# A change to a kernel

A Trainium2 kernel in raw Bass. Each change is traced through the code before it is run; then its result is given, and at the end why.

## The inputs

From the reference program:

~~~python
kernel_name = 'mk_dlrm_tower_d1_rec_r8_2a03e6'
~~~

The reference program's inputs, by name, type and shape:

~~~text
r_dense_features: float32 [2048, 128]
ids: int32 [2048, 26]
tbl_0: float32 [1000, 128]
tbl_1: float32 [1000, 128]
tbl_2: float32 [125000, 128]
tbl_3: float32 [1000, 128]
tbl_4: float32 [12500, 128]
tbl_5: float32 [1250, 128]
tbl_6: float32 [1000, 128]
tbl_7: float32 [12500, 128]
tbl_8: float32 [1000, 128]
tbl_9: float32 [1000, 128]
tbl_10: float32 [1250, 128]
tbl_11: float32 [1250, 128]
tbl_12: float32 [1000, 128]
tbl_13: float32 [1000, 128]
tbl_14: float32 [1250, 128]
tbl_15: float32 [1000, 128]
tbl_16: float32 [1250, 128]
tbl_17: float32 [1000, 128]
tbl_18: float32 [1000, 128]
tbl_19: float32 [1250, 128]
tbl_20: float32 [1250, 128]
tbl_21: float32 [12500, 128]
tbl_22: float32 [1250, 128]
tbl_23: float32 [1000, 128]
tbl_24: float32 [12500, 128]
tbl_25: float32 [1000, 128]
W_top1: float32 [479, 512]
b_top1: float32 [512]
W_top2: float32 [512, 256]
b_top2: float32 [256]
W_top3: float32 [256, 1]
~~~

## The kernel

This version passes the check below.

~~~python
import concourse.bass as bass
from concourse import mybir
from contextlib import ExitStack
NUM_HOT = 12
def dlrm_tower(nc, ids, dense, tables, ident, hot_ids, hot_tables, hot_rows, w1, b1, w2, b2, w3, out):
    fp32 = mybir.dt.float32
    fp32r = mybir.dt.float32r
    i16 = mybir.dt.int16
    i32 = mybir.dt.int32
    ALU = mybir.AluOpType
    ACT = mybir.ActivationFunctionType
    P = 128
    TILES = ids.shape[1]
    TURNS = TILES // 2
    NC = len(tables)
    NH = len(hot_tables)
    NR = NC + 1
    NF = NR + NH
    D = dense.shape[2]
    NJ = NF - 1
    HALF_K = 16
    SB = 2 * P
    HP_ROWS, HC = hot_rows.shape
    SLOTS = 4
    AHEAD = 4
    N1, N2 = w1.shape[1], w2.shape[1]
    C1, C2 = N1 // P, N2 // P
    PIECES, FILL = pair_pieces(NF)
    ZC = len(FILL)
    ZP = max(FILL)
    MOVED = 16 * len(PIECES)
    RELUS = C1 + C2
    GROUPS = [list(range(g, min(g + 4, NR))) for g in range(0, NR, 4)]
    NG = len(GROUPS)
    IDS_A = SLOTS
    HOT = [[f, f + 1] for f in range(0, NH - 2, 2)] + [[NH - 2], [NH - 1]]
    assert NG == 4 and len(HOT) == 7 and C1 == 4 and C2 == 2
    TILE0 = [("hot", 0), ("hot", 1), ("rows", 0, 0), ("hot", 2), ("rows", 0, 1), ("rows", 0, 2), ("hot", 3),
             ("rows", 0, 3), ("hot", 4), ("hot", 5), ("hot", 6)]
    TILE1 = [("rows", 1, g) for g in range(NG)]
    UNITS = TILE0 + TILE1
    U = len(UNITS)
    BANKS = 3
    assert U % BANKS == 0
    STEPS = (TILE0[:7] + [("round_pairs",)] + TILE0[7:] + [("layer", "1a"), ("gram", 0)] + TILE1[:1]
             + [("layer", "1b")] + TILE1[1:3] + [("dense",)] + TILE1[3:] + [("layer", "2"), ("gram", 1), ("layer", "3")])
    ctx = ExitStack()
    with ctx:
        def sb(name, shape, dt=fp32):
            return ctx.enter_context(nc.sbuf_tensor(name, shape, dt))
        def sem(name):
            return ctx.enter_context(nc.semaphore(name))
        base = nc.sbuf_base
        lows = sb("lows", [P, NH * HC * D + (ZC + 1) * N1])
        hot_raw = lows[:, 0:NH * HC * D].rearrange("p (f c d) -> p f c d", f=NH, c=HC)
        w1_raw = lows[:, NH * HC * D:].rearrange("p (c n) -> p c n", n=N1)
        at = (base + 31) // 32 * 32
        hot_lo = nc.alloc_sbuf_tensor_at("hot_lo", [P, NH, HC, D], fp32r, offset=at)
        w1_lo = nc.alloc_sbuf_tensor_at("w1_lo", [P, ZC + 1, N1], fp32r, offset=at + NH * HC * D * 4)
        idx = sb("idx", [P, TILES, NC], i32)
        rows = sb("rows", [P, NR, D])
        feats = sb("feats", [D, 2, P, NF])
        dense_hi = sb("dense_hi", [D, SB], fp32r)
        dense_lo = sb("dense_lo", [D, SB], fp32r)
        gram = sb("gram", [P, NJ * P])
        pairs = sb("pairs", [P, ZC, SB])
        pairs_lo = pairs[:, :, :].bitcast(fp32r)
        pairs_hi = sb("pairs_hi", [P, ZC, SB], fp32r)
        h1 = sb("h1", [P, C1, SB])
        h2 = h1[:, 0:C2, :]
        ident_sb = sb("ident_sb", [P, P])
        w1_hi = sb("w1_hi", [P, ZC + 1, N1], fp32r)
        w2_sb = sb("w2_sb", [P, C1, N2])
        w3_sb = sb("w3_sb", [P, C2])
        b1_sb = sb("b1_sb", [P, C1])
        b2_sb = sb("b2_sb", [P, C2])
        hot_hi = sb("hot_hi", [P, NH, HC, D], fp32r)
        onehot = [sb(f"onehot{n}", [P, HC, SB], fp32r) for n in range(SLOTS)]
        hot_rows_sb = sb("hot_rows_sb", [P, HC])
        ids_b = sb("ids_b", [P, NH, SB], i16)
        y = gram[64:65, 0:TURNS * SB]
        psum = ctx.enter_context(nc.psum_tensor("psum", [P, 8, 512], fp32))
        FP, ROWS_P, GP, HP = (0, 1, 2), 3, (4, 5), (6, 7)
        LAST = (HP[0], FP[0], HP[1], FP[1])
        idx_in = sem("idx_in")
        dense_in = [sem(f"dense_in{t}") for t in range(2)]
        gathered = [[sem(f"gathered{t}_{g}") for g in range(NG)] for t in range(2)]
        gathered_last = [[sem(f"gathered_last{t}_{g}") for g in range(NG)] for t in range(2)]
        raw_in = [sem(f"raw_in{f}") for f in range(NH)]
        ids_in = [sem(f"ids_in{n}") for n in range(2)]
        hot_rows_in = sem("hot_rows_in")
        ident_in = sem("ident_in")
        weights_in = sem("weights_in")
        raw_w1_in = sem("raw_w1_in")
        w1_rounded = sem("w1_rounded")
        w1_split = sem("w1_split")
        zeroed = sem("zeroed")
        pairs_rounded = sem("pairs_rounded")
        pairs_split = sem("pairs_split")
        dense_rounded = sem("dense_rounded")
        dense_split = sem("dense_split")
        hot_rounded = sem("hot_rounded")
        hot_split = sem("hot_split")
        row_numbers = sem("row_numbers")
        compared = sem("compared")
        hot_done = sem("hot_done")
        rows_done = sem("rows_done")
        feats_out = sem("feats_out")
        gram_done = [sem(f"gram_done{h}") for h in range(2)]
        gram_out = [sem(f"gram_out{h}") for h in range(2)]
        pairs_in = [sem(f"pairs_in{t}") for t in range(2)]
        mlp_a = sem("mlp_a")
        mlp_b = sem("mlp_b")
        relu_out = sem("relu_out")
        y_out = sem("y_out")
        stored = sem("stored")
        block = ctx.enter_context(nc.Block())
        def place(*unit):
            n = UNITS.index(unit)
            return n, FP[n % BANKS]
        def wait_feats(eng, s, *unit):
            eng.wait_ge(feats_out, U * s + place(*unit)[0] + 1)
        def wait_rows(eng, s, t, g):
            eng.wait_ge(rows_done, 2 * NG * s + NG * t + g + 1)
        def wait_rows_free(eng, s, t, g):
            if t == 1:
                wait_rows(eng, s, 0, g)
            elif s > 0:
                wait_rows(eng, s - 1, 1, g)
        def wait_gathered(eng, s, t, g):
            eng.wait_ge(gathered[t][g], 16 * (sum(f > 0 for f in GROUPS[g]) - 1) * (s + 1))
        def copy_gram(eng, copy, h, s, t, first):
            dst = gram[0:NJ, :].rearrange("i (j q h k) -> i j q h k", j=NJ, q=4, h=2)
            if t == 1:
                eng.wait_ge(pairs_in[0], MOVED * (s + 1))
            elif not first:
                eng.wait_ge(pairs_in[1], MOVED * s)
            eng.wait_ge(gram_done[h], 2 * s + t + 1)
            for q in range(4):
                copy(dst[:, :, q, h, :],
                     psum[32 * q:32 * q + NJ, GP[h], 0:HALF_K * NJ].rearrange(
                         "i (k j) -> i j k", j=NJ)).then_inc(gram_out[h], 1)
        def move_pairs(eng, t, pieces):
            for c, p0, n, j0, w in pieces:
                eng.dma_start(pairs[p0:p0 + n * w, c, t * P:(t + 1) * P],
                              gram[0:n, (j0 - 1) * P:(j0 - 1 + w) * P].rearrange(
                                  "i (j b) -> i j b", j=w)).then_inc(pairs_in[t], 16)
        LAST_HERE = PIECES[0::2]
        LAST_ACT = PIECES[1::2]
        @block.sync
        def _(sp):
            def load_ids(s, part):
                a, b = ((0, IDS_A), (IDS_A, NH))[part]
                if s > 0:
                    sp.wait_ge(compared, NH * (s - 1) + b)
                sp.dma_start(ids_b[:, a:b, :].rearrange("p f b -> p (f b)"),
                             hot_ids[s:s + 1, a * SB:b * SB].to_broadcast([P, (b - a) * SB])).then_inc(
                                 ids_in[part], 16)
            def load_dense(s, t):
                wait_rows_free(sp, s, t, 0)
                sp.dma_start(rows[:, 0, :], dense[2 * s + t, :, :]).then_inc(dense_in[t], 16)
            def wait_gram(s, t):
                if s == 0 and t == 0:
                    sp.wait_ge(zeroed, 1)
                elif t == 0:
                    sp.wait_ge(mlp_b, 2 * s - 1)
                for h in range(2):
                    sp.wait_ge(gram_out[h], 4 * (2 * s + t + 1))
            def load_table(f):
                src = hot_tables[f].rearrange("(p c) d -> p c d", c=HC)
                for a, b in ((0, 112), (112, HP_ROWS)):
                    sp.dma_start(hot_raw[a:b, f, :, :], src[a:b, :, :]).then_inc(raw_in[f], 16)
            sp.dma_start(hot_rows_sb[0:HP_ROWS, :], hot_rows).then_inc(hot_rows_in, 16)
            sp.dma_start(idx[:, :, :], ids).then_inc(idx_in, 16)
            sp.dma_start(ident_sb[:, :], ident).then_inc(ident_in, 16)
            load_ids(0, 0)
            load_table(0)
            load_table(1)
            load_table(2)
            load_dense(0, 0)
            load_table(3)
            load_ids(0, 1)
            for f in range(4, NH):
                load_table(f)
            sp.dma_start(w1_raw, w1.rearrange("(c p) n -> p c n", p=P)).then_inc(raw_w1_in, 16)
            sp.dma_start(w2_sb[:, :, :], w2.rearrange("(c p) n -> p c n", p=P)).then_inc(weights_in, 16)
            sp.dma_start(w3_sb[:, :], w3).then_inc(weights_in, 16)
            sp.dma_start(b1_sb[:, :], b1).then_inc(weights_in, 16)
            sp.dma_start(b2_sb[:, :], b2).then_inc(weights_in, 16)
            for s in range(TURNS):
                load_dense(s, 1)
                if s + 1 < TURNS:
                    load_ids(s + 1, 0)
                wait_gram(s, 0)
                move_pairs(sp, 0, PIECES)
                if s + 1 < TURNS:
                    load_ids(s + 1, 1)
                    load_dense(s + 1, 0)
                wait_gram(s, 1)
                move_pairs(sp, 1, PIECES if s + 1 < TURNS else LAST_HERE)
            sp.wait_ge(y_out, TURNS)
            sp.dma_start(out, y).then_inc(stored, 16)
            sp.wait_ge(stored, 16)
        @block.gpsimd
        def _(pool):
            def wait_landed(s, t, g):
                if g > 0:
                    wait_gathered(pool, s, t, g - 1)
                elif t == 0:
                    wait_gathered(pool, s - 1, 1, NG - 1)
            pool.wait_ge(idx_in, 16)
            for s in range(TURNS):
                for t in range(2):
                    for g, features in enumerate(GROUPS):
                        wait_rows_free(pool, s, t, g)
                        if s > 0:
                            wait_landed(s, t, g)
                        if s > 0 and t == 0 and g == 1:
                            pool.wait_ge(gram_done[1], 2 * s)
                        for f in features:
                            if f > 0:
                                pool.indirect_dma_start(
                                    out=rows[:, f, :], out_offset=None, in_=tables[f - 1],
                                    in_offset=bass.IndirectOffsetOnAxis(ap=idx[:, 2 * s + t, f - 1:f], axis=0),
                                ).then_inc((gathered_last if f == features[-1] else gathered)[t][g], 16)
        @block.vector
        def _(dve):
            def copy(o, x):
                return nc.vector.tensor_copy(o, x)
            def rest(f):
                dve.wait_ge(hot_rounded, f + 1)
                nc.vector.tensor_tensor(hot_lo[0:HP_ROWS, f, :, :].rearrange("p c d -> p (c d)"),
                                        hot_raw[0:HP_ROWS, f, :, :].rearrange("p c d -> p (c d)"),
                                        hot_hi[0:HP_ROWS, f, :, :].rearrange("p c d -> p (c d)").bitcast(fp32),
                                        ALU.subtract).then_inc(hot_split, 1)
            def compare(s, f, first):
                if f == 0 or f == IDS_A:
                    dve.wait_ge(ids_in[f // IDS_A], 16 * (s + 1))
                if f >= SLOTS:
                    dve.wait_ge(hot_done, NH * s + f - SLOTS + 1)
                elif not first:
                    dve.wait_ge(hot_done, NH * (s - 1) + (NH - 1 - (NH - 1 - f) % SLOTS) + 1)
                nc.vector.tensor_tensor(
                    onehot[f % SLOTS][0:HP_ROWS, :, :],
                    ids_b[0:HP_ROWS, f:f + 1, :].to_broadcast([HP_ROWS, HC, SB]),
                    psum[0:HP_ROWS, ROWS_P, 0:HC].rearrange("p (c o) -> p c o", o=1).to_broadcast(
                        [HP_ROWS, HC, SB]),
                    ALU.is_equal).then_inc(compared, 1)
            def rest_of_pairs(s):
                dve.wait_ge(pairs_rounded, s + 1)
                nc.vector.tensor_tensor(pairs_lo[0:ZP, :, :].rearrange("p c b -> p (c b)"),
                                        pairs[0:ZP, :, :].rearrange("p c b -> p (c b)"),
                                        pairs_hi[0:ZP, :, :].rearrange("p c b -> p (c b)").bitcast(fp32),
                                        ALU.subtract).then_inc(pairs_split, 1)
            def rest_of_dense(s):
                dve.wait_ge(dense_rounded, s + 1)
                nc.vector.tensor_tensor(dense_lo[:, :],
                                        feats[:, :, :, 0].rearrange("d t n -> d (t n)"),
                                        dense_hi[:, :].bitcast(fp32),
                                        ALU.subtract).then_inc(dense_split, 1)
            def turn(s, first, last):
                for f in range(SLOTS, NH):
                    compare(s, f, first)
                    if first:
                        rest(f)
                if first:
                    dve.wait_ge(w1_rounded, 1)
                    nc.vector.tensor_tensor(w1_lo[:, :, :].rearrange("p c n -> p (c n)"),
                                            w1_raw.rearrange("p c n -> p (c n)"),
                                            w1_hi[:, :, :].rearrange("p c n -> p (c n)").bitcast(fp32),
                                            ALU.subtract).then_inc(w1_split, 1)
                else:
                    rest_of_pairs(s - 1)
                if not last:
                    compare(s + 1, 0, False)
                copy_gram(dve, copy, 1, s, 0, first)
                if not last:
                    compare(s + 1, 1, False)
                    compare(s + 1, 2, False)
                rest_of_dense(s)
                if not last:
                    compare(s + 1, 3, False)
                copy_gram(dve, copy, 1, s, 1, first)
            nc.vector.memset(pairs[:, :, :], 0.0).then_inc(zeroed, 1)
            dve.wait_ge(row_numbers, 1)
            for f in range(SLOTS):
                compare(0, f, True)
                rest(f)
            turn(0, True, False)
            with dve.Fori(1, TURNS - 1) as s:
                turn(s, False, False)
            turn(TURNS - 1, False, True)
            rest_of_pairs(TURNS - 1)
        @block.scalar
        def _(act):
            def copy(o, x):
                return nc.scalar.activation(o, x, ACT.Copy)
            def round_hot(f):
                act.wait_ge(raw_in[f], 32)
                copy(hot_hi[0:HP_ROWS, f, :, :].rearrange("p c d -> p (c d)"),
                     hot_raw[0:HP_ROWS, f, :, :].rearrange("p c d -> p (c d)")).then_inc(hot_rounded, 1)
            def round_w1():
                act.wait_ge(raw_w1_in, 16)
                copy(w1_hi[:, :, :].rearrange("p c n -> p (c n)"),
                     w1_raw.rearrange("p c n -> p (c n)")).then_inc(w1_rounded, 1)
            def round_pairs(s):
                for t in range(2):
                    act.wait_ge(pairs_in[t], MOVED * (s + 1))
                copy(pairs_hi[0:ZP, :, :].rearrange("p c b -> p (c b)"),
                     pairs[0:ZP, :, :].rearrange("p c b -> p (c b)")).then_inc(pairs_rounded, 1)
            def copy_hot(s, u):
                n, bank = place("hot", u)
                a, w = HOT[u][0], len(HOT[u])
                act.wait_ge(hot_done, NH * s + a + w)
                copy(feats[:, :, :, NR + a:NR + a + w].rearrange("d t n f -> d (t n) f"),
                     psum[:, bank, 0:w * SB].rearrange("d (f n) -> d n f", f=w)).then_inc(feats_out, 1)
            def copy_rows(s, t, g, first):
                n, bank = place("rows", t, g)
                w = len(GROUPS[g])
                wait_rows(act, s, t, g)
                if g == 0 and not first:
                    act.wait_ge(dense_split, s)
                copy(feats[:, t, :, 4 * g:4 * g + w],
                     psum[:, bank, 0:w * P].rearrange("d (f n) -> d n f", f=w)).then_inc(feats_out, 1)
            def round_dense(s):
                for t in range(2):
                    wait_feats(act, s, "rows", t, 0)
                copy(dense_hi[:, :], feats[:, :, :, 0].rearrange("d t n -> d (t n)")).then_inc(dense_rounded, 1)
            def relu(dst, bias, bank, chunks):
                for n, c in enumerate(chunks):
                    nc.scalar.activation(dst[:, c, :], psum[:, bank, n * SB:(n + 1) * SB], ACT.Relu,
                                         bias=bias[:, c:c + 1]).then_inc(relu_out, 1)
            def last_layer1(s):
                for c in range(C1):
                    act.wait_ge((mlp_a, mlp_b)[c // 2], 2 * s + 1)
                    nc.scalar.activation(h1[:, c, :], psum[:, LAST[c], 0:SB], ACT.Relu,
                                         bias=b1_sb[:, c:c + 1]).then_inc(relu_out, 1)
            def layer1a(s):
                act.wait_ge(mlp_a, 2 * s + 1)
                relu(h1, b1_sb, HP[0], (0, 1))
            def layer1b(s):
                act.wait_ge(mlp_b, 2 * s + 1)
                relu(h1, b1_sb, HP[1], (2, 3))
            def layer2(s):
                act.wait_ge(mlp_a, 2 * s + 2)
                relu(h2, b2_sb, HP[0], (0, 1))
            def layer3(s):
                act.wait_ge(mlp_b, 2 * s + 2)
                copy(y[:, bass.ds(s * SB, SB)], psum[0:1, HP[1], 0:SB]).then_inc(y_out, 1)
            layers = {"1a": layer1a, "1b": layer1b, "2": layer2, "3": layer3}
            def turn(s, first):
                for kind, *n in STEPS:
                    if kind == "hot":
                        copy_hot(s, *n)
                        if first:
                            for f in (2 * n[0] + AHEAD, 2 * n[0] + AHEAD + 1):
                                if f < NH:
                                    round_hot(f)
                            if n[0] == len(HOT) - 1:
                                round_w1()
                    elif kind == "rows":
                        copy_rows(s, *n, first)
                    elif kind == "gram":
                        copy_gram(act, copy, 0, s, *n, first)
                    elif kind == "dense":
                        round_dense(s)
                    elif kind == "round_pairs" and not first:
                        round_pairs(s - 1)
                    elif kind == "layer" and not first:
                        layers[n[0]](s - 1)
            act.wait_ge(hot_rows_in, 16)
            copy(psum[0:HP_ROWS, ROWS_P, 0:HC], hot_rows_sb[0:HP_ROWS, :]).then_inc(row_numbers, 1)
            for f in range(AHEAD):
                round_hot(f)
            turn(0, True)
            act.wait_ge(weights_in, 16 * 4)
            with act.Fori(1, TURNS) as s:
                turn(s, False)
            for h in range(2):
                act.wait_ge(gram_out[h], 8 * TURNS)
            move_pairs(act, 1, LAST_ACT)
            round_pairs(TURNS - 1)
            last_layer1(TURNS - 1)
            layer2(TURNS - 1)
            layer3(TURNS - 1)
        @block.tensor
        def _(pe):
            def wait_bank(s, n):
                if not (isinstance(s, int) and U * s + n < BANKS):
                    pe.wait_ge(feats_out, U * s + n - BANKS + 1)
            def hot(s, u, first):
                n, bank = place("hot", u)
                wait_bank(s, n)
                for m, f in enumerate(HOT[u]):
                    pe.wait_ge(compared, NH * s + f + 1)
                    for part in (hot_hi, hot_lo):
                        if first:
                            pe.wait_ge(hot_rounded if part is hot_hi else hot_split, f + 1)
                        for c in range(HC):
                            mm = nc.tensor.matmul(psum[:, bank, m * SB:(m + 1) * SB],
                                                  part[0:HP_ROWS, f, c, :],
                                                  onehot[f % SLOTS][0:HP_ROWS, c, :],
                                                  start=(part is hot_hi and c == 0),
                                                  stop=(part is hot_lo and c == HC - 1))
                    mm.then_inc(hot_done, 1)
            def transposes(s, t, g):
                n, bank = place("rows", t, g)
                if g == 0:
                    pe.wait_ge(dense_in[t], 16 * (s + 1))
                wait_gathered(pe, s, t, g)
                pe.wait_ge(gathered_last[t][g], 16 * (s + 1))
                wait_bank(s, n)
                for m, f in enumerate(GROUPS[g]):
                    mm = nc.tensor.transpose(psum[:, bank, m * P:(m + 1) * P], rows[:, f, :], ident_sb[:, :])
                mm.then_inc(rows_done, 1)
            def grams(s, t, first):
                wait_feats(pe, s, *(TILE0, TILE1)[t][-1])
                for h in range(2):
                    if not (first and t == 0):
                        pe.wait_ge(gram_out[h], 4 * (2 * s + t))
                    for k in range(HALF_K):
                        for q in range(4):
                            n = 32 * q + HALF_K * h + k
                            mm = nc.tensor.matmul(psum[32 * q:32 * q + NJ, GP[h], k * NJ:(k + 1) * NJ],
                                                  feats[:, t, n, 0:NJ], feats[:, t, n, 1:NF],
                                                  start=True, stop=True)
                    mm.then_inc(gram_done[h], 1)
            def layer1_piece(o, c, n):
                z = (n - 1) % (ZC + 1)
                if n == 0:
                    rows_in, x_hi, x_lo = D, dense_hi[:, :], dense_lo[:, :]
                else:
                    rows_in, x_hi, x_lo = FILL[z], pairs_hi[0:FILL[z], z, :], pairs_lo[0:FILL[z], z, :]
                w_hi, w_lo = (w[0:rows_in, z, c * P:(c + 1) * P] for w in (w1_hi, w1_lo))
                nc.tensor.matmul(o, w_hi, x_hi, start=(n == 0), stop=False)
                nc.tensor.matmul(o, w_hi, x_lo, start=False, stop=False)
                return nc.tensor.matmul(o, w_lo, x_hi, start=False, stop=(n == ZC))
            def layer1(half, done):
                for c in (2 * half, 2 * half + 1):
                    for n in range(ZC + 1):
                        mm = layer1_piece(psum[:, HP[half], (c % 2) * SB:(c % 2 + 1) * SB], c, n)
                mm.then_inc(done, 1)
            def last_layer1(s):
                pe.wait_ge(dense_split, s + 1)
                pe.wait_ge(relu_out, RELUS * s)
                pe.wait_ge(y_out, s)
                pe.wait_ge(feats_out, U * (s + 1))
                for c in range(C1):
                    layer1_piece(psum[:, LAST[c], 0:SB], c, 0)
                pe.wait_ge(pairs_split, s + 1)
                for c in range(C1):
                    for n in range(1, ZC + 1):
                        mm = layer1_piece(psum[:, LAST[c], 0:SB], c, n)
                    if c % 2 == 1:
                        mm.then_inc((mlp_a, mlp_b)[c // 2], 1)
            def layer1a(s):
                pe.wait_ge(pairs_split, s + 1)
                pe.wait_ge(dense_split, s + 1)
                pe.wait_ge(w1_split, 1)
                if not (isinstance(s, int) and s == 0):
                    pe.wait_ge(relu_out, RELUS * s)
                layer1(0, mlp_a)
            def layer1b(s):
                if not (isinstance(s, int) and s == 0):
                    pe.wait_ge(y_out, s)
                layer1(1, mlp_b)
            def layer2(s):
                pe.wait_ge(relu_out, RELUS * s + 2)
                for m in range(C2):
                    for c in range(C1):
                        if m == 0 and c > 1:
                            pe.wait_ge(relu_out, RELUS * s + c + 1)
                        mm = nc.tensor.matmul(psum[:, HP[0], m * SB:(m + 1) * SB],
                                              w2_sb[:, c, m * P:(m + 1) * P], h1[:, c, :],
                                              start=(c == 0), stop=(c == C1 - 1))
                mm.then_inc(mlp_a, 1)
            def layer3(s):
                pe.wait_ge(relu_out, RELUS * (s + 1))
                for m in range(C2):
                    mm = nc.tensor.matmul(psum[0:1, HP[1], 0:SB], w3_sb[:, m:m + 1], h2[:, m, :],
                                          start=(m == 0), stop=(m == C2 - 1))
                mm.then_inc(mlp_b, 1)
            layers = {"1a": layer1a, "1b": layer1b, "2": layer2, "3": layer3}
            def turn(s, first):
                for kind, *n in STEPS:
                    if kind == "hot":
                        hot(s, *n, first)
                    elif kind == "rows":
                        transposes(s, *n)
                    elif kind == "gram":
                        grams(s, *n, first)
                    elif kind == "layer" and not first:
                        layers[n[0]](s - 1)
            pe.wait_ge(ident_in, 16)
            turn(0, True)
            pe.wait_ge(weights_in, 16 * 4)
            with pe.Fori(1, TURNS) as s:
                turn(s, False)
            last_layer1(TURNS - 1)
            layer2(TURNS - 1)
            layer3(TURNS - 1)
def pair_pieces(nf):
    blocks, top = [], nf - 1
    while top > 0:
        w = min(3, top)
        blocks.append((top, top - w + 1, w))
        top -= w
    size = [n * w for n, _, w in blocks]
    def place(fill, at):
        if at == len(blocks):
            return []
        for c in range(len(fill)):
            if fill[c] + size[at] <= 128:
                rest = place(fill[:c] + [fill[c] + size[at]] + fill[c + 1:], at + 1)
                if rest is not None:
                    return [c] + rest
        return None
    chunks = -(-sum(size) // 128)
    while (placed := place([0] * chunks, 0)) is None:
        chunks += 1
    fill, pieces = [0] * chunks, []
    for c, (n, j0, w) in zip(placed, blocks):
        pieces.append((c, fill[c], n, j0, w))
        fill[c] += n * w
    return pieces, fill
def kernel(**inputs):
    import numpy as np
    import concourse.bacc as bacc
    from concourse.bass_utils import run_bass_kernel_spmd
    ids = np.asarray(inputs["ids"])
    dense = np.asarray(inputs["r_dense_features"])
    w1 = np.asarray(inputs["W_top1"])
    tables = [np.asarray(inputs[f"tbl_{f}"]) for f in range(ids.shape[1])]
    batch, d = dense.shape
    nf = len(tables) + 1
    hot = [f for f, x in enumerate(tables) if x.shape[0] == 1000][:NUM_HOT]
    cold = [f for f in range(len(tables)) if f not in hot]
    order = [0] + [f + 1 for f in cold + hot]
    def by_tile(a):
        return a.reshape(batch // 128, 128, -1)
    pieces, fill = pair_pieces(nf)
    rows = np.full((len(fill) + 1, 128), -1)
    row_of = {(i, j): n for n, (i, j) in enumerate(zip(*np.triu_indices(nf, 1)))}
    for c, p0, n, j0, w in pieces:
        for i in range(n):
            for j in range(j0, j0 + w):
                if i < j:
                    rows[c, p0 + w * i + j - j0] = row_of[tuple(sorted((order[i], order[j])))]
    rows[-1, :d] = len(row_of) + np.arange(d)
    padded = np.concatenate([w1, np.zeros((1, w1.shape[1]), w1.dtype)])
    arrays = {
        "ids": by_tile(ids)[:, :, cold].transpose(1, 0, 2),
        "dense": by_tile(dense),
        "ident": np.eye(128, dtype=np.float32),
        "hot_ids": np.ascontiguousarray(ids[:, hot].T).view(np.int16)[:, 0::2].reshape(
            len(hot), batch // 256, 256).transpose(1, 0, 2).reshape(batch // 256, -1),
        "hot_rows": np.arange(1000, dtype=np.float32).reshape(125, 8),
        "w1": padded[rows.ravel()],
        "b1": np.asarray(inputs["b_top1"]).reshape(-1, 128).T,
        "w2": np.asarray(inputs["W_top2"]),
        "b2": np.asarray(inputs["b_top2"]).reshape(-1, 128).T,
        "w3": np.asarray(inputs["W_top3"]).reshape(-1, 128).T,
    }
    for f, x in enumerate(tables):
        arrays[f"table{f}"] = x
    arrays = {k: np.ascontiguousarray(v) for k, v in arrays.items()}
    nc = bacc.Bacc("TRN2", target_bir_lowering=False, num_devices=1, dynamic_dma_scratch_size=8192)
    ap = {k: nc.dram_tensor(k, v.shape, mybir.dt.from_np(v.dtype), kind="ExternalInput").ap()
          for k, v in arrays.items()}
    out = nc.dram_tensor("out", (1, batch), mybir.dt.float32, kind="ExternalOutput").ap()
    dlrm_tower(nc, ap["ids"], ap["dense"], [ap[f"table{f}"] for f in cold], ap["ident"], ap["hot_ids"],
               [ap[f"table{f}"] for f in hot], ap["hot_rows"],
               ap["w1"], ap["b1"], ap["w2"], ap["b2"], ap["w3"], out)
    r = run_bass_kernel_spmd(nc, [arrays], core_ids=[0])
    return r.results[0]["out"].reshape(batch, 1)
~~~

## The check

Each version is built for the chip and then run in the instruction-level simulator with its race detector on. The run must end, and the outputs must be finite and agree with the reference within bounds. A version can fail by a data race, a semaphore race, a deadlock, NaN or inf, wrong values, a read of memory that it has not written, or a refusal by the build. The simulator fills memory that was never written with NaN and refuses most reads of bytes that still belong to an earlier tile.

## Change 1, to the kernel above

~~~diff
--- before.py
+++ after.py
@@ -57,6 +57,7 @@
         at = (base + 31) // 32 * 32
         hot_lo = nc.alloc_sbuf_tensor_at("hot_lo", [P, NH, HC, D], fp32r, offset=at)
         w1_lo = nc.alloc_sbuf_tensor_at("w1_lo", [P, ZC + 1, N1], fp32r, offset=at + NH * HC * D * 4)
+        w1_whole = lows[:, 0:(ZC + 1) * N1].rearrange("p (c n) -> p c n", n=N1)
         idx = sb("idx", [P, TILES, NC], i32)
         rows = sb("rows", [P, NR, D])
         feats = sb("feats", [D, 2, P, NF])
@@ -81,7 +82,9 @@
         y = gram[64:65, 0:TURNS * SB]
         psum = ctx.enter_context(nc.psum_tensor("psum", [P, 8, 512], fp32))
         FP, ROWS_P, GP, HP = (0, 1, 2), 3, (4, 5), (6, 7)
-        LAST = (HP[0], FP[0], HP[1], FP[1])
+        LAST1 = FP + (HP[0],)
+        LAST2 = (ROWS_P, HP[1])
+        LAST3 = GP[0]
         idx_in = sem("idx_in")
         dense_in = [sem(f"dense_in{t}") for t in range(2)]
         gathered = [[sem(f"gathered{t}_{g}") for g in range(NG)] for t in range(2)]
@@ -114,6 +117,11 @@
         relu_out = sem("relu_out")
         y_out = sem("y_out")
         stored = sem("stored")
+        whole_w1_in = sem("whole_w1_in")
+        last_layer1_done = [sem(f"last_layer1_done{t}") for t in range(2)]
+        last_layer2_done = [sem(f"last_layer2_done{t}") for t in range(2)]
+        last_layer3_done = sem("last_layer3_done")
+        last_relu_out = [sem(f"last_relu_out{t}") for t in range(2)]
         block = ctx.enter_context(nc.Block())
         def place(*unit):
             n = UNITS.index(unit)
@@ -196,6 +204,9 @@
                 if s + 1 < TURNS:
                     load_ids(s + 1, 1)
                     load_dense(s + 1, 0)
+                else:
+                    sp.wait_ge(hot_done, NH * TURNS)
+                    sp.dma_start(w1_whole, w1.rearrange("(c p) n -> p c n", p=P)).then_inc(whole_w1_in, 16)
                 wait_gram(s, 1)
                 move_pairs(sp, 1, PIECES if s + 1 < TURNS else LAST_HERE)
             sp.wait_ge(y_out, TURNS)
@@ -290,7 +301,15 @@
             with dve.Fori(1, TURNS - 1) as s:
                 turn(s, False, False)
             turn(TURNS - 1, False, True)
-            rest_of_pairs(TURNS - 1)
+            def last_relu(dst, bias, src, c):
+                nc.vector.tensor_scalar(dst[:, c, 0:P], src, bias[:, c:c + 1], 0.0, ALU.add, ALU.max).then_inc(
+                    last_relu_out[0], 1)
+            for c in range(C1):
+                dve.wait_ge(last_layer1_done[0], c + 1)
+                last_relu(h1, b1_sb, psum[:, LAST1[c], 0:P], c)
+            dve.wait_ge(last_layer2_done[0], 1)
+            for m in range(C2):
+                last_relu(h2, b2_sb, psum[:, LAST2[0], m * P:(m + 1) * P], m)
         @block.scalar
         def _(act):
             def copy(o, x):
@@ -330,11 +349,8 @@
                 for n, c in enumerate(chunks):
                     nc.scalar.activation(dst[:, c, :], psum[:, bank, n * SB:(n + 1) * SB], ACT.Relu,
                                          bias=bias[:, c:c + 1]).then_inc(relu_out, 1)
-            def last_layer1(s):
-                for c in range(C1):
-                    act.wait_ge((mlp_a, mlp_b)[c // 2], 2 * s + 1)
-                    nc.scalar.activation(h1[:, c, :], psum[:, LAST[c], 0:SB], ACT.Relu,
-                                         bias=b1_sb[:, c:c + 1]).then_inc(relu_out, 1)
+            def last_relu(dst, bias, src, c):
+                nc.scalar.activation(dst[:, c, P:SB], src, ACT.Relu, bias=bias[:, c:c + 1]).then_inc(last_relu_out[1], 1)
             def layer1a(s):
                 act.wait_ge(mlp_a, 2 * s + 1)
                 relu(h1, b1_sb, HP[0], (0, 1))
@@ -379,10 +395,14 @@
             for h in range(2):
                 act.wait_ge(gram_out[h], 8 * TURNS)
             move_pairs(act, 1, LAST_ACT)
-            round_pairs(TURNS - 1)
-            last_layer1(TURNS - 1)
-            layer2(TURNS - 1)
-            layer3(TURNS - 1)
+            for c in range(C1):
+                act.wait_ge(last_layer1_done[1], c + 1)
+                last_relu(h1, b1_sb, psum[:, LAST1[c], P:SB], c)
+            act.wait_ge(last_layer2_done[1], 1)
+            for m in range(C2):
+                last_relu(h2, b2_sb, psum[:, LAST2[1], m * P:(m + 1) * P], m)
+            act.wait_ge(last_layer3_done, 1)
+            copy(y[:, (TURNS - 1) * SB:TURNS * SB], psum[0:1, LAST3, 0:SB]).then_inc(y_out, 1)
         @block.tensor
         def _(pe):
             def wait_bank(s, n):
@@ -440,19 +460,48 @@
                     for n in range(ZC + 1):
                         mm = layer1_piece(psum[:, HP[half], (c % 2) * SB:(c % 2 + 1) * SB], c, n)
                 mm.then_inc(done, 1)
-            def last_layer1(s):
-                pe.wait_ge(dense_split, s + 1)
-                pe.wait_ge(relu_out, RELUS * s)
-                pe.wait_ge(y_out, s)
-                pe.wait_ge(feats_out, U * (s + 1))
+            def last_dense(t):
                 for c in range(C1):
-                    layer1_piece(psum[:, LAST[c], 0:SB], c, 0)
-                pe.wait_ge(pairs_split, s + 1)
+                    nc.tensor.matmul(psum[:, LAST1[c], t * P:(t + 1) * P], w1_whole[0:D, ZC, c * P:(c + 1) * P],
+                                     feats[:, t, :, 0], start=True, stop=False)
+            def last_pairs(t):
+                pe.wait_ge(pairs_in[t], MOVED * TURNS)
                 for c in range(C1):
-                    for n in range(1, ZC + 1):
-                        mm = layer1_piece(psum[:, LAST[c], 0:SB], c, n)
-                    if c % 2 == 1:
-                        mm.then_inc((mlp_a, mlp_b)[c // 2], 1)
+                    for z in range(ZC):
+                        mm = nc.tensor.matmul(psum[:, LAST1[c], t * P:(t + 1) * P],
+                                              w1_whole[0:FILL[z], z, c * P:(c + 1) * P],
+                                              pairs[0:FILL[z], z, t * P:(t + 1) * P],
+                                              start=False, stop=(z == ZC - 1))
+                    mm.then_inc(last_layer1_done[t], 1)
+            def last_layer2(t):
+                for m in range(C2):
+                    for c in range(C1):
+                        if m == 0:
+                            pe.wait_ge(last_relu_out[t], c + 1)
+                        mm = nc.tensor.matmul(psum[:, LAST2[t], m * P:(m + 1) * P],
+                                              w2_sb[:, c, m * P:(m + 1) * P], h1[:, c, t * P:(t + 1) * P],
+                                              start=(c == 0), stop=(c == C1 - 1))
+                mm.then_inc(last_layer2_done[t], 1)
+            def last_layer3(t):
+                for m in range(C2):
+                    pe.wait_ge(last_relu_out[t], C1 + m + 1)
+                    mm = nc.tensor.matmul(psum[0:1, LAST3, t * P:(t + 1) * P], w3_sb[:, m:m + 1],
+                                          h2[:, m, t * P:(t + 1) * P], start=(m == 0), stop=(m == C2 - 1))
+                return mm
+            def last_layers():
+                pe.wait_ge(whole_w1_in, 16)
+                pe.wait_ge(feats_out, U * TURNS)
+                pe.wait_ge(relu_out, RELUS * (TURNS - 1))
+                last_dense(0)
+                last_pairs(0)
+                last_layer2(0)
+                last_dense(1)
+                pe.wait_ge(gram_out[0], 8 * TURNS)
+                last_layer3(0)
+                last_pairs(1)
+                pe.wait_ge(y_out, TURNS - 1)
+                last_layer2(1)
+                last_layer3(1).then_inc(last_layer3_done, 1)
             def layer1a(s):
                 pe.wait_ge(pairs_split, s + 1)
                 pe.wait_ge(dense_split, s + 1)
@@ -496,9 +545,7 @@
             pe.wait_ge(weights_in, 16 * 4)
             with pe.Fori(1, TURNS) as s:
                 turn(s, False)
-            last_layer1(TURNS - 1)
-            layer2(TURNS - 1)
-            layer3(TURNS - 1)
+            last_layers()
 def pair_pieces(nf):
     blocks, top = [], nf - 1
     while top > 0:
~~~

### Trace

1. Hunks in order.
 - `w1_whole`: a new view of `lows`, columns 0 to (ZC+1)*N1.
 - `LAST` becomes `LAST1` = banks 0, 1, 2, 6; `LAST2` = banks 3, 7; `LAST3` = bank 4.
 - Eight new semaphores.
 - SP, last turn: wait on `hot_done`, then DMA `w1` into `w1_whole`.
 - DVE tail: `rest_of_pairs(TURNS - 1)` goes; `last_relu` for columns 0:P comes.
 - ACT: `last_layer1` goes; `last_relu` for columns P:SB and a final copy into `y` come. The tail's `round_pairs`, `layer2` and `layer3` go.
 - PE: `last_layers` replaces `last_layer1`, `layer2` and `layer3` for the last turn.

2. Sizes. `psum[:, bank, ...]` is copied to `feats` with D partitions, so D = 128. The sizes NH = 12 and HC = 8 follow from `NUM_HOT` and the (125, 8) `hot_rows`. With 26 tables NF would be 27 (NG == 4 allows NR 13 to 16). The block sizes are then 78, 69, 60, 51, 42, 33, 24, 15, 4, total 376, and they fit three chunks (126, 126, 124), so ZC = 3. `w1_whole` is 4*512 = 2048 columns; `hot_raw` and `hot_lo` take 12*8*128 = 12288. The new view therefore overlays only features 0 and 1 of the hot tables and stays below `w1_lo`, which begins after column 12288 and is still read by `layer1a` and `layer1b` of turn TURNS-2.

3. Does the new DMA overwrite live hot data? The readers of `hot_lo` are PE matmuls, and the last one for each feature does `mm.then_inc(hot_done, 1)`, 12 per turn. SP waits for `NH * TURNS`, so every hot matmul of the last turn has completed. The older accesses (table DMA, `round_hot` on ACT, `rest` on DVE) precede the PE reads through `hot_rounded` and `hot_split`. Closed. PE reads the new bytes only after `pe.wait_ge(whole_w1_in, 16)`, the full count that the Trainium skill's DMA page demands. All 128 partitions are written, since `w1` has (ZC+1)*128 padded rows.

4. Can that wait on SP block? At s = TURNS-1 SP has already passed `wait_gram(s, 0)`, whose grams follow all of TILE0 on PE, hot units included. The DMA does not delay anything PE needs before `last_layers`. The `mlp_b` wait there is 2*(TURNS-1)-1, which `layer1b(TURNS-2)` supplies; the removed increments belonged to turn TURNS-1, and their only waiters were the removed ACT steps. The waiters of the last `pairs_rounded`, `pairs_split` and `relu_out` were removed too, on DVE and PE. No orphan wait.

5. PE entry. `feats_out` reaches U*TURNS, so ACT has finished with banks 0, 1, 2 and `feats` is complete. `relu_out` at 6*(TURNS-1) is exactly the count of turns 0 to TURNS-2, so bank 6 has been read by `layer2(TURNS-2)`. `weights_in` was awaited earlier. `last_dense(0)` uses `feats[:, t, :, 0]`, [128, 128] fp32, against `w1_whole[0:D, ZC, ...]`; chunk ZC holds the dense rows, as in `layer1_piece` with n = 0, where z = (-1) % 4 = 3. Values match.

6. `last_pairs(0)` waits `pairs_in[0]` at MOVED*TURNS: nine pieces times 16 per turn, all turns on SP. Who last changed `pairs` there? The `pairs_lo` remainder of TURNS-2 is written by DVE and read by PE before `mlp_b`, then SP overwrites it with the raw fp32 products. So PE reads whole fp32 values, not remainders. For t = 1, SP gives `LAST_HERE` and ACT gives `LAST_ACT`, five and four pieces, and the wait again needs the full sum. No other DMA can fill that count. Columns 0:P and P:SB are disjoint, so t = 1 transfers may run beside the t = 0 matmuls.

7. Accumulation flags: `last_dense(1)` uses `start=True` in the same banks as t = 0. The PSUM page says this clears bits across the whole bank and leaves data. Is the t = 0 group closed? `last_pairs(0)` ended it earlier in PE order, so only data matters and it stays. Inside t = 0, nothing else starts in banks 0, 1, 2, 6 between dense and pairs. Inside t = 1, only `last_layer3(0)` intervenes, in bank 4. `last_layer2` runs m = 0 to completion before m = 1.

8. Bank collisions on t = 0. DVE reads bank `LAST1[c]` after `last_layer1_done[0]` >= c+1, while PE writes the next bank. Would `last_dense(1)` write bank 6 while DVE still reads it? `last_layer2(0)` waits `last_relu_out[0]` for 1, 2, 3, 4 before then, so all four reads are over. On t = 1, ACT reads a bank after its own increment and PE does not return to it.

9. Bank 3 held the row numbers, read by DVE compares. PE waited on `compared` NH*s+f+1 up to the last feature, so the last compare is done; `last_layer2(0)` then overwrites it with `start=True`. Bank 7: `pe.wait_ge(y_out, TURNS - 1)` follows ACT's copies of all earlier turns. Bank 4: ACT's gram copies count 8 per turn, and PE waits `gram_out[0]` at 8*TURNS before `last_layer3(0)`. DVE works on bank 5 meanwhile, untouched here.

10. `h2` aliases `h1`. DVE writes `h2[:, m, 0:P]` after `last_layer2_done[0]`, which rides on the last layer 2 matmul; matmuls complete in order, so every `h1` read is past. The second half repeats this on ACT. The first `h1` writes come after a PE increment issued behind `layer3(TURNS-2)`, the last reader of the old `h2`; ACT's old writes are behind PE's `relu_out` wait. `last_layer3` waits C1+m+1 = 5, then 6, and six increments exist per half.

11. DVE operands: `tensor_scalar` with one PSUM input, a `[P, 1]` fp32 pointer scalar in SBUF, an immediate 0.0, add then max into SBUF fp32. That is legal and equals relu(x+b). DVE has no direct wait for `b1_sb`; PE's `weights_in` wait precedes the `last_layer1_done` increment, so the order is transitive.

12. Cycles at the end? PE waits for DVE relus; DVE first finishes `copy_gram(..., 1, s, 1, ...)`, which needs `pairs_in[0]` and `gram_done[1]`, both from before. ACT issues `LAST_ACT` before any wait on `last_layer1_done[1]`. The final copy follows `last_layer3_done`, brings `y_out` to TURNS, and SP stores. It writes partition 64 of `gram`, while the moves read partitions below 27.

13. Weighing: no fault was found. The riskiest new access is the `w1` DMA over live hot-table bytes, closed by `sp.wait_ge(hot_done, NH * TURNS)`; next is the reuse of the layer 1 banks, closed by `pe.wait_ge(last_relu_out[t], c + 1)`. Full fp32 products should be at least as accurate as the split ones. The forecast is a pass.

Verdict before the run: it passes the check (chance of passing: 89 in 100).

### Result

The version passed the check. It also gave the right result on a Trainium2 chip.

## Why change 1 passed

A near version failed with a data race:

~~~text
PsumBankConflict: PSUM bank conflict (core 0): DVE READ(psum) and the earlier PE WRITE(psum) both use PSUM bank 3, partitions 0-31, and nothing orders them: the earlier instruction is PE instruction #4254 and engine DVE is only synchronized with PE instructions through #4250.
Prior Instruction I-2838 :  PE Matmult out=[dt.float32@psum_set+1664:[[4096, 128], [1, 128]]] in=[dt.float32@h1_set+768:[[1024, 128], [1, 128]], dt.float32@w2_sb_set+896:[[1024, 128], [1, 128]]] start_tensor_calc=False stop_tensor_calc=True tile_size=(128, 128) tile_position=(0, 0)  update:S[last_layer2_done0]++1
[cut]
~~~

From that version to this one:

~~~diff
--- before.py
+++ after.py
@@ -308,6 +308,6 @@
                 dve.wait_ge(last_layer1_done[0], c + 1)
                 last_relu(h1, b1_sb, psum[:, LAST1[c], 0:P], c)
+            dve.wait_ge(last_layer2_done[0], 1)
             for m in range(C2):
-                dve.wait_ge(last_layer2_done[0], m + 1)
                 last_relu(h2, b2_sb, psum[:, LAST2[0], m * P:(m + 1) * P], m)
         @block.scalar
@@ -399,6 +399,6 @@
                 act.wait_ge(last_layer1_done[1], c + 1)
                 last_relu(h1, b1_sb, psum[:, LAST1[c], P:SB], c)
+            act.wait_ge(last_layer2_done[1], 1)
             for m in range(C2):
-                act.wait_ge(last_layer2_done[1], m + 1)
                 last_relu(h2, b2_sb, psum[:, LAST2[1], m * P:(m + 1) * P], m)
             act.wait_ge(last_layer3_done, 1)
@@ -482,5 +482,5 @@
                                               w2_sb[:, c, m * P:(m + 1) * P], h1[:, c, t * P:(t + 1) * P],
                                               start=(c == 0), stop=(c == C1 - 1))
-                    mm.then_inc(last_layer2_done[t], 1)
+                mm.then_inc(last_layer2_done[t], 1)
             def last_layer3(t):
                 for m in range(C2):
~~~

`last_layer2(t)` puts both output halves in one bank: bank 3 for t = 0, bank 7 for t = 1, at columns 0:128 and 128:256. In the near version `mm.then_inc(last_layer2_done[t], 1)` stood inside the `m` loop, and DVE waited for `m + 1`. The m = 0 relu could then read bank 3 while PE still wrote m = 1.

The message fits. Output offset 1664 = 3*512 + 128 is the m = 1 half. Inputs `h1_set+768` and `w2_sb_set+896` are its c = 3 matmul, PE #4254. DVE is synchronized only through #4250, four matmuls back, which is the end of m = 0. The DVE read is likely the m = 0 relu, which the printed part of the message does not show. The PSUM page states the rule: two engines on one bank and quadrant collide even at disjoint columns.

In the passing version the increment sits after both loops, and DVE and ACT each wait for 1 before their `m` loop. No reader enters the bank until m = 1 has completed. The same line protects `h2`, an alias of `h1[:, 0:C2, :]`: an early m = 0 relu could overwrite chunk 0 while m = 1 still multiplies it (not run separately). Layer 1 can keep its per-chunk increments because each `LAST1[c]` is a different bank.

The trace in hindsight. Step 10 came closest: it saw that `last_layer2_done` "rides on the last layer 2 matmul", but used this only for the `h1`/`h2` alias. No step asked whether the m = 0 read shares a bank with the m = 1 write. Step 8 asked that only of layer 1, step 9 only of the older uses of banks 3, 7 and 4, and step 13 ranked other risks first.

Step 2's "(126, 126, 124)" is false as a chunk order: for its sizes `pair_pieces` returns fill 126, 124, 126. Nothing depends on that order. The 26 tables there, and the nine pieces of step 6, rest on the table count of the printed inputs. The pass and the chip's right result show that the unsplit products are accurate enough for the bounds; they do not test step 13's claim that these are at least as accurate as the split ones.

To carry over. When a loop writes several column ranges of one PSUM bank and another engine drains them, check that the count the reader waits for is reached only after that loop's last write to the bank, or that the writer waits for the read before its next range.
